# A change to a kernel

A Trainium2 kernel in raw Bass. Each change is traced through the code before it is run; then its result is given, and at the end why.

## The inputs

From the reference program:

~~~python
kernel_name = 'mk_hybrid_d1_jaxref_r4_a27b57'
~~~

The reference program's inputs, by name, type and shape:

~~~text
L0_attn_a_x: float32 [8, 512, 256]
L0_attn_a_Wq: float32 [256, 256]
L0_attn_a_Wkv: float32 [256, 256]
L0_attn_a_Wo: float32 [256, 256]
L0_attn_a_bo: float32 [256]
L0_attn_a_Wo0: float32 [256, 256]
L0_attn_a_bo0: float32 [256]
L0_attn_b_Wr: float32 [256, 256]
L0_attn_b_Wk: float32 [256, 256]
L0_attn_b_Wv: float32 [256, 256]
L0_attn_b_Wg: float32 [256, 256]
L0_attn_b_Wt: float32 [256, 256]
L0_attn_b_Wa: float32 [256, 256]
L0_attn_b_Wb: float32 [256, 256]
L0_attn_b_Wo: float32 [256, 256]
L0_attn_b_conv_w: float32 [256, 1, 4]
L0_attn_b_base_decay: float32 [256]
L0_attn_b_ln_weight: float32 [256]
L0_ffn_w_up: float32 [1024, 256]
L0_ffn_w_down: float32 [256, 1024]
~~~

## The kernel

This version passes the check below. Parts that the changes do not touch are left out, as marked.

~~~python
from contextlib import ExitStack
import numpy as np
import concourse.bass as bass
from concourse import mybir
F32 = mybir.dt.float32
F16 = mybir.dt.float16
BF16 = mybir.dt.bfloat16
ALU = mybir.AluOpType
ACT = mybir.ActivationFunctionType
AXX = mybir.AxisListType.X
B, L, D = 8, 512, 256
P = 128
H, HD = 16, 16
NT = L // P
KD = D // P
SEG = L // 8
FF = 1024
NF = FF // P
LANES = 16
WCH = D * FF // LANES // B
HI_X, HI_H = 2.0 ** 11, 2.0 ** 7
LN_EPS = 1e-5
STEPS = 8
RENORM = 4
CH = 64
NB = CH // STEPS
NCH = L // CH
QKK, QW, QKKA, QK, QV, QR, QG = range(7)
PAIRS = 7 * HD
PB = PAIRS // NB
def row(ap, n=HD):
    return ap.unsqueeze(1).to_broadcast([P, HD, n])
def col(ap, n=HD):
    return ap.unsqueeze(2).to_broadcast([P, n, HD])
def ij(ap):
    return ap.rearrange("p (i j) -> p i j", j=HD)
def build(nc, a_in, out):
    with ExitStack() as ctx:
        def sem(name):
            return ctx.enter_context(nc.semaphore(name))
        def sb(name, shape, dt=F32, where=ctx):
            return where.enter_context(nc.sbuf_tensor(name, shape, dt))
# ... lines 43 to 51 left out
        ident = sb("ident", [P, P])
# ... lines 53 to 60 left out
        bank = [ctx.enter_context(nc.psum_tensor(f"bank{i}", [P, 512], F32)) for i in range(8)]
# ... lines 62 to 90 left out
        V = sb("V", [P, NT, H, HD + 1], F32, mid)
# ... lines 92 to 107 left out
        late = ctx
        y = sb("y", [P, D], F32, late)
        yTs = sb("yTs", [P, KD, 3 + P], F32, late)
        yT = sb("yT", [P, 2, KD, 2, B, CH], F32, late)
        tm = sb("tm", [P, PB, 2, P // 2], F32, late)
        R = sb("R", [P, 2, CH, PAIRS], F32, late)
        stg = sb("stg", [P, STEPS, 5, HD], F32, late)
        U = sb("U", [P, 2, STEPS, HD * HD], F32, late)
        sg = sb("sg", [P, STEPS, HD], F32, late)
        sgh = sb("sgh", [P, CH + 1, HD], F32, late)
        lam = sb("lam", [P, HD], F32, late)
        xs = sb("xs", [P, 2, HD * HD], F32, late)
        wu = sb("wu", [P, HD * HD], F32, late)
        zz = sb("zz", [P, HD * HD], F32, late)
        kv = sb("kv", [P, HD * HD], F32, late)
        pn = sb("pn", [P, 2, HD], F32, late)
        small = sb("small", [P, 6, HD], F32, late)
        rt, kap, sgl, nl, rl, pl = (small[:, i, :] for i in range(6))
        wkk = sb("wkk", [P, 3, HD], F32, late)
        rs = sb("rs", [P, STEPS + CH, HD], F32, late)
        ov = sb("ov", [P, CH, HD], F32, late)
        ovs = sb("ovs", [P, 2, CH], F32, late)
        gos = sb("gos", [P, D], F32, late)
        go = sb("go", [P, 2, B, D], F32, late)
        fac = sb("fac", [P, CH, HD], F32, late)
# ... lines 133 to 137 left out
        ld_w, ld_c, ld_x0, ld_x, cst, ini = (sem(n) for n in "ld_w ld_c ld_x0 ld_x cst ini".split())
        w_ld, w_abs, w_scan, w_car, w_lan, w_cp, w_tree, w_thr, w_neg, w_q = (
            sem("w_" + n) for n in "ld abs scan car lan cp tree thr neg q".split())
        A = {n: sem("a_" + n) for n in (
            "bs ag ve sd rs xn xt xc pj rp zr v vs hiq lo qt qc kc s mx ex pt pc pv rd on ot oc op x1 x2").split()}
        F = {n: sem("f_" + n) for n in (
            "bs ag ve sd dn rs sc xn xt hi lo up g hh hl sq ss sm sr s1 s2 dnm x").split()}
        C = {n: sem("c_" + n) for n in (
            "bs mc ag ve sd rs nm yn yt yc hal yd cv x1 pj ev tr rc gt fn w1 w2 w3 w4 ka").split()}
        S = {n: sem("s_" + n) for n in (
            "u x sq pn rt sg kap z d k wu lam rsum rse stg wl pl sl sgc nl rl sl2").split()}
        O = {n: sem("o_" + n) for n in "f0 f1 f2 f3 ov os t1 t1c gs gt gc pr sq sd dn rs t x".split()}
        st_out = sem("st_out")
        def ffn_pe(pe, i):
            pe.wait_ge(w_q, 2)
            if i == 0:
                pe.wait_ge(A["x2"], B * NT)
            with pe.Fori(i * B, i * B + B) as b:
                pe.wait_ge(F["xn"], b * NT + (i * NT + NT))
                pe.wait_ge(F["sr"], b)
                for k in range(KD):
                    for u in range(NT):
                        last = pe.transpose(bank[k][:, u * P:(u + 1) * P], xn[:, u, k * P:(k + 1) * P], ident[:, :])
                    last.then_inc(F["xt"], 1)
                pe.wait_ge(F["hi"], b * KD + KD)
                pe.wait_ge(F["lo"], b * KD + KD)
                for n in range(NF + 1):
                    if n < NF:
                        if n >= 2:
                            pe.wait_ge(F["g"], b * NF + n - 1)
                        else:
                            pe.wait_ge(F["g"], b * NF)
                        for part in range(2):
                            for k in range(KD):
                                last = pe.matmul(bank[2 + n % 2][:, :], wup[:, k, n * P:(n + 1) * P], xh[:, part, k, :],
                                                 start=(part == 0 and k == 0), stop=(part == 1 and k == KD - 1))
                        last.then_inc(F["up"], 1)
                    if n >= 1:
                        e = n - 1
                        pe.wait_ge(F["hh"], b * NF + n)
                        pe.wait_ge(F["hl"], b * NF + n)
                        if e == 0:
                            pe.wait_ge(F["x"], b * NT)
                        for u in range(NT):
                            for part in range(2):
                                last = pe.matmul(bank[4 + u][:, 0:D], hh[:, e % 2, part, u * P:(u + 1) * P], wdn[:, e, :],
                                                 start=(e == 0 and part == 0), stop=(e == NF - 1 and part == 1))
                        last.then_inc(F["dnm"], 1)
                pe.wait_ge(F["ss"], b * NF + NF)
                for u in range(NT):
                    last = pe.matmul(bank[0][:, u:u + 1], ssq[:, (NF - 1) % 2, u * P:(u + 1) * P], ones[:, 0:1],
                                     start=True, stop=True, skip_group_check=True)
                last.then_inc(F["sm"], 1)
# ... lines 191 to 218 left out
        def recurrence_stats(dve, q, tile):
            dve.wait_ge(F["x"], q * NT)
            dve.wait_ge(C["ag"], q * NT)
            for u in range(NT):
                dve.bn_stats(st_b[:, u, :], x[:, bass.ds(tile + u, 1), :].squeeze(1)).then_inc(C["bs"], 1)
            dve.wait_ge(C["mc"], q)
            dve.wait_ge(C["bs"], q * NT + NT)
            dve.memset(pad[:, :], 0.0)
            for u in range(NT):
                dve.bn_aggr(mv_b[:, u, :], st_b[:, u, :]).then_inc(C["ag"], 1)
            dve.wait_ge(C["ag"], q * NT + NT)
            dve.tensor_copy(mean_b[:, bass.ds(tile, NT), :], mv_b[:, :, :]).then_inc(C["mc"], 1)
# ... lines 231 to 325 left out
        NCST, NINI = 12, 13
        def beside(n):
            return (n // 2 + 1 if n % 2 == 0 and n < 2 * NT - 2 else None,
                    n + 1 if -1 <= n < NCH - 1 else None,
                    n - 1 if 1 <= n <= NCH else None,
                    (n - 3) // 2 if n % 2 == 1 and n >= 3 else None)
        NLC, NLW = 16 * 8, 16 * (6 + B)
        @block.tensor
        def _(pe):
            pe.wait_ge(ld_c, NLC)
            pe.wait_ge(ini, 6)
            with pe.Fori(0, B) as b:
# ... lines 338 to 377 left out
                def heads(v):
                    return [2 * (4 * (v // 2) + i) + v % 2 for i in range(4)]
                for w in range(n_units + 4):
# ... lines 381 to 420 left out
                    if w >= 6 and v == 0:
                        pe.wait_ge(A["on"], b * NT + u + 1)
                        pe.wait_ge(A["oc"], b * NT + u)
                        for k in range(KD):
                            last = pe.transpose(bank[0][:, k * P:(k + 1) * P],
                                                o_a[:, k * 8:(k + 1) * 8, :].rearrange("p h d -> p (h d)"), ident[:, :])
                        last.then_inc(A["ot"], 1)
                    if w >= 6 and v == 1:
                        pe.wait_ge(A["oc"], b * NT + u + 1)
                        pe.wait_ge(A["x1"], b * NT + u)
                        parts = ((0, SEG, 0), (SEG, P, 1)) if u == 0 else ((0, P, 1),)
# ... lines 432 to 438 left out
            pe.wait_ge(A["ex"], B * 16)
            pe.transpose(bank[7][:, 0:2 * LANES], carry[:, 0:1].to_broadcast([2 * LANES, P]),
                         ident[0:2 * LANES, 0:2 * LANES]).then_inc(w_lan, 1)
            ffn_pe(pe, 0)
            pe.wait_ge(cst, NCST)
            pe.wait_ge(ini, NINI)
            pe.matmul(bank[0][:, 0:P], ident[:, :], U[:, 1, STEPS - 1, 0:P], start=True, stop=True).then_inc(S["rsum"], 1)
            def project(n, m, g):
                pc = beside(n)[1]
                if pc is None:
                    return
                pe.wait_ge(C["ev"], (pc * NB + m) * 4)
                for e in range(2):
                    for k in range(KD):
                        last = pe.matmul(bank[1 + g][:, e * PB * H:(e + 1) * PB * H],
                                         yT[:, (pc // 2) % 2, k, pc % 2, 4 * g + 2 * e:4 * g + 2 * e + 2, :
                                            ].rearrange("p w t -> p (w t)"),
                                         wcat[:, k, bass.ds(m * (PB * H), PB * H)],
                                         start=(k == 0), stop=(k == KD - 1), skip_group_check=True)
                last.then_inc(C["pj"], 1)
            for n in range(-2, NCH + 2):
# ... lines 460 to 468 left out
                with pe.Fori(0, NB // 2) as pair:
                    for half in range(2):
# ... lines 471 to 513 left out
                        if oc is not None:
                            pe.wait_ge(O["os"], oc * NB + m + 1)
                            pe.wait_ge(O["t1c"], oc * NB + m)
                            rows = (oc % 2) * CH
                            for e in range(2):
                                last = pe.matmul(bank[7][rows:rows + CH, e * P:(e + 1) * P], ovs[:, e, :], ident[:, :],
                                                 start=True, stop=True, skip_group_check=True)
                            last.then_inc(O["t1"], 1)
                        if 0 <= n < NCH:
                            pe.wait_ge(S["u"], n * CH + m * STEPS + STEPS)
                            pe.wait_ge(S["rse"], n * (NB + 1) + m + 1)
                            steps = U[:, half, :, :].rearrange("p t (i j) -> p t i j", j=HD)
                            for j in range(HD):
                                last = pe.matmul(bank[0][:, 0:P].rearrange("p (t i) -> p t i", i=HD),
                                                 ident[:, :], steps[:, :, :, j], start=(j == 0), stop=(j == HD - 1))
                            last.then_inc(S["rsum"], 1)
            ffn_pe(pe, 1)
        @block.scalar
        def _(act):
            act.wait_ge(A["ve"], 1)
            act.activation(sd[:, 0, :], vv[:, 0, :], ACT.Sqrt).then_inc(A["sd"], 1)
            with act.Fori(0, B) as b:
                for k in range(KD):
                    act.wait_ge(A["xt"], b * KD + k + 1)
                    act.activation(xnT[:, k, :], bank[k][:, :], ACT.Copy).then_inc(A["xc"], 1)
                act.wait_ge(A["pv"], b * 16)
                act.wait_ge(A["s"], b * 16)
                for u in range(NT + 1):
                    if u < NT:
                        act.wait_ge(A["zr"], b * NT + u + 1)
                        if u >= 2:
                            act.wait_ge(A["qt"], b * 2 * NT + 2 * (u - 1))
                        act.activation(V[:, u, :, 0:HD], zr[:, u % 2, 1, :, :], ACT.Copy).then_inc(A["v"], 1)
                        act.activation(qk4[:, u % 2, 0, :, 0:4:2, :],
                                       zr[:, u % 2, 0, :, :].unsqueeze(2).to_broadcast([P, H, 2, HD]),
                                       ACT.Copy).then_inc(A["hiq"], 1)
                        act.activation(qk4[:, u % 2, 1, :, 0:2, :],
                                       zr[:, u % 2, 1, :, :].unsqueeze(2).to_broadcast([P, H, 2, HD]),
                                       ACT.Copy).then_inc(A["hiq"], 1)
                    if u >= 1:
                        e = u - 1
                        act.wait_ge(A["qt"], b * 2 * NT + 2 * e + 1)
                        act.activation(qT[:, :, e * P:(e + 1) * P],
                                       bank[4][:, :].bitcast(F16).rearrange("p (h t) -> p h t", t=P),
                                       ACT.Copy).then_inc(A["qc"], 1)
                for w in range(NT * 4 + 3):
                    if w == 1:
# ... lines 561 to 598 left out
            def evacuate_pairs(n, m, g):
                pc = beside(n)[1]
                if pc is None:
                    return
                act.wait_ge(C["tr"], (pc * NB + m) * 2 + g + 1)
                act.activation(R[:, pc % 2, 0:CH, bass.ds(m * PB + g * (PB // 2), PB // 2)].rearrange("p t r -> p r t"),
                               bank[3 + g][:, 0:PB // 2 * CH].rearrange("p (r t) -> p r t", t=CH),
                               ACT.Copy).then_inc(C["rc"], 1)
            def normalise(n, m):
                yt = beside(n)[0]
                if yt is None:
                    return
                act.wait_ge(C["yt"], yt * B + m)
                act.activation(y[:, :], x[:, bass.ds(m * NT + yt, 1), :].squeeze(1), ACT.Identity,
                               bias=ln_b[:, 2, bass.ds(m * NT + yt, 1)],
                               scale=ln_b[:, 1, bass.ds(m * NT + yt, 1)]).then_inc(C["yn"], 1)
            def evacuate_features(n, m):
                yt, _, _, ot = beside(n)
                if yt is not None:
                    slot = (m % 4) * 2 + m // 4
                    act.wait_ge(C["yt"], yt * B + m + 1)
                    act.wait_ge(C["cv"], yt * B + m)
                    act.activation(yTs[:, :, 3:], bank[5][:, 0:D].rearrange("p (k t) -> p k t", t=P),
                                   ACT.Copy).then_inc(C["yc"], 1)
                    if yt >= 1:
                        act.activation(yTs[:, :, 0:3], yT[:, 1 - yt % 2, :, 1, bass.ds(slot, 1), CH - 3:].squeeze(2),
                                       ACT.Copy).then_inc(C["hal"], 1)
                    act.wait_ge(C["yc"], yt * B + m + 1)
                    act.activation(yT[:, yt % 2, :, :, bass.ds(slot, 1), :].squeeze(3),
                                   yTs[:, :, 3:].rearrange("p k (s t) -> p k s t", t=CH), ACT.Copy).then_inc(C["yd"], 1)
                if ot is not None:
                    act.wait_ge(O["gt"], ot * B + m + 1)
                    act.wait_ge(O["pr"], ot * B + m)
                    act.activation(goT[:, :, :], bank[5][:, 0:D].rearrange("p (k t) -> p k t", t=P),
                                   ACT.Copy).then_inc(O["gc"], 1)
            def stage_outputs(n, m):
                oc = beside(n)[2]
                if oc is not None:
                    act.wait_ge(O["ov"], oc + 1)
                    act.wait_ge(O["t1"], oc * NB + m)
                    act.activation(ovs[:, :, :], ov[:, :, bass.ds(m * 2, 2)].rearrange("p t e -> p e t"),
                                   ACT.Copy).then_inc(O["os"], 1)
            def stage_batch(n, m):
                ot = beside(n)[3]
                if ot is not None:
                    act.wait_ge(O["gt"], ot * B + m)
                    act.activation(gos[:, :], go[:, ot % 2, bass.ds(m, 1), :].squeeze(1), ACT.Copy).then_inc(O["gs"], 1)
            def evacuate_outputs(n, m):
                oc = beside(n)[2]
                if oc is None:
                    return
                act.wait_ge(O["t1"], oc * NB + m + 1)
                rows = (oc % 2) * CH
                act.activation(go[rows:rows + CH, (oc // 2) % 2, :, :].rearrange("p b (h i) -> p (b h) i", i=HD)[
                    :, :, bass.ds(m * 2, 2)].rearrange("p q i -> p i q"),
                    bank[7][rows:rows + CH, 0:2 * P].rearrange("p (i q) -> p i q", i=2), ACT.Copy).then_inc(O["t1c"], 1)
            def output_rms(n, m, part):
                ot = beside(n)[3]
                if ot is None:
                    return
                i = ot * B + m
                if part == 0:
                    act.wait_ge(O["pr"], i + 1)
                    act.wait_ge(O["dn"], i)
                    act.activation(osq[:, :], bank[6][:, 0:D], ACT.Square, accum_out=oss[:, 0, 0:1]).then_inc(O["sq"], 1)
                else:
                    act.wait_ge(O["sq"], i + 1)
                    act.activation(oss[:, 1, 0:1], oss[:, 0, 0:1], ACT.Sqrt, scale=1.0 / D).then_inc(O["sd"], 1)
            for n in range(-2, NCH + 2):
                yt, pc, oc, ot = beside(n)
                running = 0 <= n < NCH
                if 1 <= n <= NCH:
                    act.wait_ge(S["nl"], n)
                    act.activation(rl, nl, ACT.Sqrt, scale=1.0 / HD).then_inc(S["rl"], 1)
                if running:
                    par = n % 2
                    act.wait_ge(C["rc"], (n + 1) * NB * 2)
                    wv = R[:, par, 0:CH, QW * HD:(QW + 1) * HD]
                    act.activation(wv, wv, ACT.Exp).then_inc(C["w1"], 1)
                    act.wait_ge(C["w1"], n + 1)
                    act.activation(wv, wv, ACT.Exp, scale=-1.0).then_inc(C["w2"], 1)
                    rg = R[:, par, 0:CH, QR * HD:]
                    act.activation(rg, rg, ACT.Exp, scale=-1.0).then_inc(C["gt"], 1)
                if 1 <= n <= NCH:
                    act.wait_ge(S["rsum"], 1 + n * NB)
                    act.activation(rs[:, CH:, :], bank[0][:, 0:P].rearrange("p (t i) -> p t i", i=HD),
                                   ACT.Copy).then_inc(S["rse"], 1)
                if running:
                    act.wait_ge(C["w4"], n + 1)
                    act.wait_ge(C["ka"], n + 1)
                    for g in range(2):
                        act.activation(stg[:, g * RENORM:(g + 1) * RENORM, :, :].rearrange("p t q i -> p t (q i)"),
                                       R[:, par, g * RENORM:(g + 1) * RENORM, 0:5 * HD], ACT.Copy).then_inc(S["stg"], 1)
                if running:
                    act.activation(warm[:, :], ones[:, 0:1], ACT.Sqrt)
                if yt is not None and yt >= 1:
                    act.wait_ge(C["yd"], yt * B)
                    act.wait_ge(C["hal"], max(yt - 2, 0) * B)
                    act.wait_ge(C["pj"], max(yt - 1, 0) * 4 * NB)
                if oc is not None:
                    act.wait_ge(O["gs"], max(oc // 2 - 1, 0) * B)
                if ot is not None:
                    act.wait_ge(O["t1c"], (2 * ot + 2) * NB)
                if pc is not None and pc >= 2:
                    act.wait_ge(O["ov"], pc - 1)
                with act.Fori(0, NB // 2) as pair:
                    for half in range(2):
# ... lines 706 to 718 left out
                        else:
                            t0 = act.snap(n * CH + m * STEPS)
                            ahead = act.snap((m + 1) % NB * STEPS)
                            for j in range(STEPS):
                                act.wait_ge(S["pn"], t0 + (j + 1))
                                act.activation(rt, pn[:, 1, :], ACT.Sqrt, scale=1.0 / HD).then_inc(S["rt"], 1)
                                if j == 0:
                                    normalise(n, m)
                                    stage_batch(n, m)
                                if j == 2:
                                    evacuate_projection(n, m, 0)
                                if j == 3:
                                    evacuate_features(n, m)
                                    act.wait_ge(S["rsum"], n * NB + m + 1)
                                    act.activation(rs[:, bass.ds(m * STEPS, STEPS), :],
                                                   bank[0][:, 0:P].rearrange("p (t i) -> p t i", i=HD),
                                                   ACT.Copy).then_inc(S["rse"], 1)
                                if j == 4:
                                    act.wait_ge(S["u"], t0 + RENORM)
                                    act.activation(stg[:, 0:RENORM, :, :].rearrange("p t q i -> p t (q i)"),
                                                   R[:, par, bass.ds(ahead, RENORM), 0:5 * HD],
                                                   ACT.Copy).then_inc(S["stg"], 1)
                                    evacuate_projection(n, m, 1)
                                if j == 5:
                                    stage_outputs(n, m)
                                    output_rms(n, m, 0)
# ... lines 745 to 747 left out
                                if j == 7:
                                    evacuate_pairs(n, m, 1)
                                    evacuate_outputs(n, m)
                                act.wait_ge(S["u"], t0 + (j + 1))
                                act.activation(xs[:, 1, :], U[:, half, j, :], ACT.Square).then_inc(S["sq"], 1)
                                if j == STEPS - 1:
                                    act.activation(stg[:, RENORM:, :, :].rearrange("p t q i -> p t (q i)"),
                                                   R[:, par, bass.ds(ahead + RENORM, RENORM), 0:5 * HD],
                                                   ACT.Copy).then_inc(S["stg"], 1)
                                    act.activation(sgh[:, bass.ds(m * STEPS, STEPS), :], sg[:, :, :],
                                                   ACT.Copy).then_inc(S["sgc"], 1)
            ffn_act(act, 1)
        @block.vector
        def _(dve):
            dve.memset(ones[:, :], 1.0).then_inc(cst, 1)
            dve.memset(V[:, :, :, :], 1.0).then_inc(ini, 1)
            dve.memset(Vs[:, :, :, :], 0.0).then_inc(ini, 1)
            dve.memset(kT[:, :, 0:SEG], 0.0).then_inc(ini, 1)
            dve.memset(carry[:, :], 0.0).then_inc(w_car, 1)
            dve.wait_ge(ld_c, NLC)
            for half, full in ((identh[:, :], ident[:, :]), (identb[:, :], ident[:, :]), (mask[:, :, :], mask_f[:, :, :])):
                dve.tensor_copy(half, full).then_inc(ini, 1)
            dve.wait_ge(ld_x0, 16)
            dve.wait_ge(ini, 6)
            def layernorm_stats(b, tile):
                for u in range(NT):
                    dve.bn_stats(st[:, u, :], x[:, bass.ds(tile + u, 1), :].squeeze(1)).then_inc(A["bs"], 1)
                dve.wait_ge(A["bs"], b * NT + NT)
                dve.memset(pad[:, :], 0.0)
                for u in range(NT):
                    dve.bn_aggr(mv[:, u, :], st[:, u, :]).then_inc(A["ag"], 1)
                dve.wait_ge(A["ag"], b * NT + NT)
                dve.tensor_scalar(vv[:, 0, :], mv[:, :, 1], LN_EPS, None, ALU.add).then_inc(A["ve"], 1)
            def layernorm_apply(b, tile):
                dve.wait_ge(A["sd"], b + 1)
                dve.reciprocal(rstd[:, :], sd[:, 0, :]).then_inc(A["rs"], 1)
                dve.wait_ge(A["rs"], b + 1)
                dve.wait_ge(A["xt"], b * KD)
                for u in range(NT):
                    dve.tensor_scalar(xn[:, u, :], x[:, bass.ds(tile + u, 1), :].squeeze(1), mv[:, u, 0:1],
                                      rstd[:, u:u + 1], ALU.subtract, ALU.mult).then_inc(A["xn"], 1)
# ... lines 789 to 874 left out
            for tap in range(4):
                for k in range(KD):
                    dve.tensor_scalar(dconv[:, tap, k, :], ident[:, :], conv[:, k, tap:tap + 1], 0.1,
                                      ALU.mult, ALU.mult).then_inc(cst, 1)
            dve.wait_ge(cst, 9)
            for k in range(KD):
                dve.tensor_tensor(dconv[:, 3, k, :], dconv[:, 3, k, :], ident[:, :], ALU.add).then_inc(cst, 1)
            dve.tensor_tensor(stack[:, :], ident[:, 0:CH], ident[:, CH:], ALU.add).then_inc(cst, 1)
            dve.wait_ge(w_lan, 1)
            dve.tensor_copy(lsum[:, :, :], bank[7][:, 0:2 * LANES].rearrange("p (w l) -> p w l", l=LANES)).then_inc(w_cp, 1)
            dve.wait_ge(w_cp, 1)
            for n, half in enumerate((8, 4, 2, 1)):
                if n:
                    dve.wait_ge(w_tree, n)
                dve.tensor_tensor(lsum[:, :, 0:half], lsum[:, :, 0:half], lsum[:, :, half:2 * half],
                                  ALU.add).then_inc(w_tree, 1)
            dve.wait_ge(w_tree, 4)
            for s, sign in enumerate((0.5, -0.5)):
                dve.tensor_scalar(thr[:, s, :], lsum[:, :, 0], sign / (D * FF), None, ALU.mult).then_inc(w_thr, 1)
            dve.wait_ge(w_thr, 2)
            for w, dst in enumerate((wup, wdn)):
# ... lines 896 to 899 left out
                dve.scalar_tensor_tensor(dst[:, :, :].rearrange("p k n -> p (k n)"), wraw[:, w, :], thr[:, 0, w:w + 1],
                                         wneg[:, :], ALU.is_gt, ALU.subtract).then_inc(w_q, 1)
            dve.wait_ge(A["x2"], B * NT)
            dve.wait_ge(A["xn"], B * NT + NT)
            ffn_dve(dve, 0)
            recurrence_stats(dve, B, (B - 1) * NT)
            dve.memset(U[:, :, :, :], 0.0).then_inc(ini, 1)
            dve.memset(sg[:, :, :], 1.0 / LN_EPS).then_inc(ini, 1)
            dve.memset(lam[:, :], 1.0).then_inc(ini, 1)
            dve.memset(xs[:, 1, :], 0.0).then_inc(ini, 1)
            dve.memset(warm[:, :], 0.0).then_inc(ini, 1)
            dve.memset(tm[:, :, :, :], 0.0).then_inc(ini, 1)
            dve.memset(yTs[:, :, 0:3], 0.0).then_inc(ini, 1)
            dve.wait_ge(C["mc"], B + 1)
            dve.tensor_scalar(ln_b[:, 0, :], mean_b[:, :, 1], LN_EPS, None, ALU.add).then_inc(C["ve"], 1)
            dve.wait_ge(C["sd"], 1)
            dve.reciprocal(ln_b[:, 1, :], ln_b[:, 1, :]).then_inc(C["rs"], 1)
            dve.wait_ge(C["rs"], 1)
            dve.scalar_tensor_tensor(ln_b[:, 2, :], mean_b[:, :, 0], -1.0, ln_b[:, 1, :], ALU.mult, ALU.mult).then_inc(C["nm"], 1)
            dve.wait_ge(ini, NINI)
            def add_convolution(n, m):
                yt = beside(n)[0]
                if yt is None:
                    return
                dve.wait_ge(C["cv"], yt * B + m + 1)
                xt = x[:, bass.ds(m * NT + yt, 1), :].squeeze(1)
                dve.tensor_tensor(xt, xt, bank[6][:, 0:D], ALU.add).then_inc(C["x1"], 1)
            def add_output(n, m, part):
                ot = beside(n)[3]
                if ot is None:
                    return
                i = ot * B + m
                if part == 0:
                    dve.wait_ge(O["sd"], i + 1)
                    dve.tensor_scalar(oss[:, 2, 0:1], oss[:, 1, 0:1], 1e-6, None, ALU.add).then_inc(O["dn"], 1)
                elif part == 1:
                    dve.wait_ge(O["dn"], i + 1)
                    dve.reciprocal(oss[:, 2, 0:1], oss[:, 2, 0:1]).then_inc(O["rs"], 1)
                elif part == 2:
                    dve.wait_ge(O["rs"], i + 1)
                    dve.wait_ge(O["x"], i)
                    dve.scalar_tensor_tensor(otmp[:, :], bank[6][:, 0:D], oss[:, 2, 0:1], ln_w[:, :],
                                             ALU.mult, ALU.mult).then_inc(O["t"], 1)
                else:
                    dve.wait_ge(O["t"], i + 1)
                    xt = x[:, bass.ds(m * NT + ot, 1), :].squeeze(1)
                    dve.tensor_tensor(xt, xt, otmp[:, :], ALU.add).then_inc(O["x"], 1)
            for n in range(-2, NCH + 2):
                running = 0 <= n < NCH
                if 1 <= n <= NCH:
                    dve.wait_ge(S["sq"], n * CH)
                    dve.tensor_reduce(nl, ij(xs[:, 1, :]), AXX, ALU.add).then_inc(S["nl"], 1)
                if running:
                    par = n % 2
                if 1 <= n <= NCH:
                    dve.wait_ge(S["rl"], n)
                    dve.wait_ge(S["sgc"], n * NB)
                    dve.scalar_tensor_tensor(sgh[:, CH, :], sg[:, STEPS - 1, :], LN_EPS, rl, ALU.mult,
                                             ALU.add).then_inc(S["sl2"], 1)
                if 1 <= n <= NCH:
                    dve.wait_ge(O["f1"], n)
                    dve.wait_ge(S["sl2"], n)
                    dve.tensor_tensor(fac[:, :, :], fac[:, :, :], sgh[:, 1:CH + 1, :], ALU.mult).then_inc(O["f2"], 1)
                    dve.wait_ge(O["f2"], n)
                    dve.reciprocal(fac[:, 0:CH // 2, :], fac[:, 0:CH // 2, :]).then_inc(O["f3"], 1)
                if running:
                    wv = R[:, par, 0:CH, QW * HD:(QW + 1) * HD]
                    dve.wait_ge(C["w3"], n + 1)
                    dve.tensor_scalar(wv, wv, 0.01, 0.99, ALU.max, ALU.min).then_inc(C["w4"], 1)
                if 1 <= n <= NCH:
                    dve.reciprocal(fac[:, CH // 2:, :], fac[:, CH // 2:, :]).then_inc(O["f3"], 1)
                if not running:
                    with dve.Fori(0, NB) as m:
                        add_convolution(n, m)
                        for part in range(4):
                            add_output(n, m, part)
                    continue
                with dve.Fori(0, NB // 2) as pair:
                    for half in range(2):
                        m = pair * 2 + half
                        t0 = dve.snap(n * CH + m * STEPS)
                        r0 = dve.snap(n * (2 * NB) + m * 2)
                        s0 = dve.snap(n * (2 * NB + 2) + m * 2)
                        for j in range(STEPS):
                            pj, g = (j - 1) % STEPS, j // RENORM
                            ren = j % RENORM == 0
                            t1 = t0 + (j + 1)
                            kk, w_, kka, k_, v_ = (stg[:, j, i, :] for i in range(5))
                            u = ij(U[:, half if j else 1 - half, pj, :])
                            if ren:
                                dve.wait_ge(S["stg"], s0 + (g + 1))
                                dve.wait_ge(S["lam"], r0 + g)
                                dve.tensor_tensor(wkk[:, :, :], stg[:, j, QW:QK + 1, :],
                                                  lam[:, :].unsqueeze(1).to_broadcast([P, 3, HD]), ALU.mult).then_inc(S["wl"], 1)
                                w_ = wkk[:, 0, :]
                                k_ = wkk[:, 2, :]
                            dve.wait_ge(S["u"], t0 + j)
                            dve.tensor_tensor(ij(xs[:, 0, :]), u, row(kk), ALU.mult).then_inc(S["x"], 1)
                            if ren:
                                dve.wait_ge(S["wl"], r0 + (g + 1))
                            dve.tensor_tensor(ij(wu[:, :]), u, col(w_), ALU.mult).then_inc(S["wu"], 1)
                            dve.wait_ge(S["x"], t1)
                            dve.wait_ge(S["sq"], t0 + j)
                            dve.tensor_reduce(pn[:, :, :].rearrange("p a i -> p (a i)"),
                                              xs[:, :, :].rearrange("p a (i j) -> p (a i) j", j=HD), AXX,
                                              ALU.add).then_inc(S["pn"], 1)
                            if j == 6:
                                add_convolution(n, m)
                            if j == 7:
                                add_output(n, m, 2)
                            dve.wait_ge(S["pn"], t1)
                            p_ = pn[:, 0, :]
                            if ren:
                                dve.tensor_tensor(pl, p_, lam[:, :], ALU.mult).then_inc(S["pl"], 1)
                                dve.wait_ge(S["pl"], r0 + (g + 1))
                                p_ = pl
                            dve.tensor_tensor(ij(zz[:, :]), col(p_), row(kka), ALU.mult).then_inc(S["z"], 1)
                            dve.wait_ge(S["rt"], t1)
                            if j % RENORM == 1:
                                dve.wait_ge(S["sl"], r0 + (g + 1))
                            dve.scalar_tensor_tensor(sg[:, j, :], sgl if j % RENORM == 1 else sg[:, pj, :], LN_EPS, rt,
                                                     ALU.mult, ALU.add).then_inc(S["sg"], 1)
                            dve.wait_ge(S["sg"], t1)
                            s_ = sg[:, j, :]
                            dve.tensor_tensor(kap, s_, k_, ALU.mult).then_inc(S["kap"], 1)
                            dve.wait_ge(S["z"], t1)
                            dve.wait_ge(S["wu"], t1)
                            dve.tensor_tensor(wu[:, :], wu[:, :], zz[:, :], ALU.subtract).then_inc(S["d"], 1)
                            dve.wait_ge(S["kap"], t1)
                            dve.tensor_tensor(ij(kv[:, :]), col(kap), row(v_), ALU.mult).then_inc(S["k"], 1)
                            if ren:
                                dve.tensor_tensor(sgl, s_, lam[:, :], ALU.mult).then_inc(S["sl"], 1)
                            if j % RENORM == RENORM - 1:
                                dve.reciprocal(lam[:, :], sg[:, j, :]).then_inc(S["lam"], 1)
                            if j == 7:
                                add_output(n, m, 3)
                            dve.wait_ge(S["k"], t1)
                            dve.wait_ge(S["d"], t1)
                            if j == 0:
                                dve.wait_ge(S["rsum"], n * NB + m)
                                dve.wait_ge(S["sgc"], n * NB + m)
                            dve.tensor_tensor(U[:, half, j, :], wu[:, :], kv[:, :], ALU.add).then_inc(S["u"], 1)
                            if j == 6:
                                add_output(n, m, 0)
                            if j == 6:
                                add_output(n, m, 1)
            ffn_dve(dve, 1)
        @block.gpsimd
        def _(pool):
            def a_times_kk(n):
                pool.wait_ge(C["rc"], n * NB * 2 + -(-(QKKA + 1) * HD // PB) * 2)
                kka = R[:, n % 2, 0:CH, QKKA * HD:(QKKA + 1) * HD]
                pool.tensor_tensor(kka, kka, R[:, n % 2, 0:CH, QKK * HD:(QKK + 1) * HD], ALU.mult).then_inc(C["ka"], 1)
            def w_times_decay(n):
                wv = R[:, n % 2, 0:CH, QW * HD:(QW + 1) * HD]
                pool.wait_ge(C["w2"], n + 1)
                pool.tensor_tensor(wv, wv, decay[:, :].unsqueeze(1).to_broadcast([P, CH, HD]), ALU.mult).then_inc(C["w3"], 1)
            a_times_kk(0)
            pool.wait_ge(C["fn"], 1)
            w_times_decay(0)
            for n in range(1, NCH + 1):
                e_rg = R[:, (n - 1) % 2, 0:CH, QR * HD:]
                pool.wait_ge(C["gt"], n)
                pool.tensor_scalar(e_rg, e_rg, 1.0, None, ALU.add).then_inc(O["f0"], 1)
                pool.wait_ge(O["f0"], n)
                if n >= 2:
                    pool.wait_ge(O["ov"], n - 1)
                pool.tensor_tensor(fac[:, :, :], e_rg[:, :, 0:HD], e_rg[:, :, HD:], ALU.mult).then_inc(O["f1"], 1)
                if n < NCH:
                    a_times_kk(n)
                    w_times_decay(n)
                pool.wait_ge(O["f3"], n * 2)
                pool.wait_ge(S["rse"], n * (NB + 1))
                if n >= 2:
                    pool.wait_ge(O["os"], (n - 1) * NB)
                pool.tensor_tensor(ov[:, :, :], rs[:, STEPS:, :], fac[:, :, :], ALU.mult).then_inc(O["ov"], 1)
def constants():
    eye = np.eye(P, dtype=np.float32)
    m = np.zeros((P, 2, P), np.float32)
    q = np.arange(P)[:, None] % SEG
    k = np.arange(P)[None, :]
    m[:, 1, :] = np.where((k >= SEG) & (k - SEG > q), -(2.0 ** 120), 0.0)
    m[:, 0, :] = m[:, 1, :]
    m[0:SEG, 0, 0:SEG] = -(2.0 ** 120)
    inv = (1.0 / np.float32(10000.0) ** (np.arange(0, HD, 2, dtype=np.float32) / np.float32(HD))).astype(np.float32)
    ang = np.arange(L, dtype=np.float32)[:, None] * inv[None, :]
    cos = np.cos(ang.astype(np.float64))
    sin = np.sin(ang.astype(np.float64))
    t = np.zeros((L, 2, 2, HD))
    for w, scale in enumerate((HD ** -0.5, 1.0)):
        t[:, 0, w, :] = np.concatenate([cos, cos], -1) * scale
        t[:, 1, w, :] = np.concatenate([-sin, sin], -1) * scale
    t = t.reshape(NT, P, 2, 2, HD).transpose(1, 0, 2, 3, 4)
    return {"c_ident": eye, "c_mask": m, "c_rope": np.ascontiguousarray(t.astype(np.float32))}
# ... lines 1094 to 1106 left out
def kernel(**inputs):
# ... lines 1108 to 1111 left out
    for name, a in {**layout(inputs), **constants()}.items():
        a = np.ascontiguousarray(a)
        arrays["in_" + name] = a
        args[name] = nc.dram_tensor("in_" + name, a.shape, mybir.dt.from_np(a.dtype), kind="ExternalInput").ap()
    out = nc.dram_tensor("out_x", (B, L, D), F32, kind="ExternalOutput").ap()
# ... lines 1117 to 1120 left out
~~~

## The check

Each version is built for the chip and then run in the instruction-level simulator with its race detector on. The run must end, and the outputs must be finite and agree with the reference within bounds. A version can fail by a data race, a semaphore race, a deadlock, NaN or inf, wrong values, a read of memory that it has not written, or a refusal by the build. The simulator fills memory that was never written with NaN and refuses most reads of bytes that still belong to an earlier tile.

## Change 1, to the kernel above

~~~diff
--- before.py
+++ after.py
@@ -111,19 +111,22 @@
         yT = sb("yT", [P, 2, KD, 2, B, CH], F32, late)
         tm = sb("tm", [P, PB, 2, P // 2], F32, late)
         R = sb("R", [P, 2, CH, PAIRS], F32, late)
+        kkp = bank[0][:, 256:384].rearrange("p (t j) -> p t j", j=HD)
+        kv0 = sb("kv0", [P, 2, HD * HD], F32, late)
         stg = sb("stg", [P, STEPS, 5, HD], F32, late)
         U = sb("U", [P, 2, STEPS, HD * HD], F32, late)
         sg = sb("sg", [P, STEPS, HD], F32, late)
         sgh = sb("sgh", [P, CH + 1, HD], F32, late)
-        lam = sb("lam", [P, HD], F32, late)
         xs = sb("xs", [P, 2, HD * HD], F32, late)
         wu = sb("wu", [P, HD * HD], F32, late)
-        zz = sb("zz", [P, HD * HD], F32, late)
+        zz = bank[0][:, 0:HD * HD]
+        lam = bank[0][:, 384:400]
+        rsum = bank[7][:, 256:384]
         kv = sb("kv", [P, HD * HD], F32, late)
         pn = sb("pn", [P, 2, HD], F32, late)
-        small = sb("small", [P, 6, HD], F32, late)
-        rt, kap, sgl, nl, rl, pl = (small[:, i, :] for i in range(6))
-        wkk = sb("wkk", [P, 3, HD], F32, late)
+        small = sb("small", [P, 5, HD], F32, late)
+        rt, sgl, nl, rl, pl = (small[:, i, :] for i in range(5))
+        wkk = sb("wkk", [P, 1, HD], F32, late)
         rs = sb("rs", [P, STEPS + CH, HD], F32, late)
         ov = sb("ov", [P, CH, HD], F32, late)
         ovs = sb("ovs", [P, 2, CH], F32, late)
@@ -145,7 +148,7 @@
         C = {n: sem("c_" + n) for n in (
             "bs mc ag ve sd rs nm yn yt yc hal yd cv x1 pj ev tr rc gt fn w1 w2 w3 w4 ka").split()}
         S = {n: sem("s_" + n) for n in (
-            "u x sq pn rt sg kap z d k wu lam rsum rse stg wl pl sl sgc nl rl sl2").split()}
+            "u x sq pn rt sg z d k wu lam rsum rse stg kp k0 wl pl sl sgc nl rl sl2").split()}
         O = {n: sem("o_" + n) for n in "f0 f1 f2 f3 ov os t1 t1c gs gt gc pr sq sd dn rs t x".split()}
         st_out = sem("st_out")
         def ffn_pe(pe, i):
@@ -442,7 +445,7 @@
             ffn_pe(pe, 0)
             pe.wait_ge(cst, NCST)
             pe.wait_ge(ini, NINI)
-            pe.matmul(bank[0][:, 0:P], ident[:, :], U[:, 1, STEPS - 1, 0:P], start=True, stop=True).then_inc(S["rsum"], 1)
+            pe.matmul(rsum, ident[:, :], U[:, 1, STEPS - 1, 0:P], start=True, stop=True).then_inc(S["rsum"], 1)
             def project(n, m, g):
                 pc = beside(n)[1]
                 if pc is None:
@@ -522,9 +525,11 @@
                         if 0 <= n < NCH:
                             pe.wait_ge(S["u"], n * CH + m * STEPS + STEPS)
                             pe.wait_ge(S["rse"], n * (NB + 1) + m + 1)
+                            if oc is not None:
+                                pe.wait_ge(O["t1c"], oc * NB + m + 1)
                             steps = U[:, half, :, :].rearrange("p t (i j) -> p t i j", j=HD)
                             for j in range(HD):
-                                last = pe.matmul(bank[0][:, 0:P].rearrange("p (t i) -> p t i", i=HD),
+                                last = pe.matmul(rsum.rearrange("p (t i) -> p t i", i=HD),
                                                  ident[:, :], steps[:, :, :, j], start=(j == 0), stop=(j == HD - 1))
                             last.then_inc(S["rsum"], 1)
             ffn_pe(pe, 1)
@@ -681,11 +686,12 @@
                     act.activation(rg, rg, ACT.Exp, scale=-1.0).then_inc(C["gt"], 1)
                 if 1 <= n <= NCH:
                     act.wait_ge(S["rsum"], 1 + n * NB)
-                    act.activation(rs[:, CH:, :], bank[0][:, 0:P].rearrange("p (t i) -> p t i", i=HD),
+                    act.activation(rs[:, CH:, :], rsum.rearrange("p (t i) -> p t i", i=HD),
                                    ACT.Copy).then_inc(S["rse"], 1)
                 if running:
                     act.wait_ge(C["w4"], n + 1)
                     act.wait_ge(C["ka"], n + 1)
+                    act.wait_ge(S["k0"], n * (CH + 1))
                     for g in range(2):
                         act.activation(stg[:, g * RENORM:(g + 1) * RENORM, :, :].rearrange("p t q i -> p t (q i)"),
                                        R[:, par, g * RENORM:(g + 1) * RENORM, 0:5 * HD], ACT.Copy).then_inc(S["stg"], 1)
@@ -731,7 +737,7 @@
                                     evacuate_features(n, m)
                                     act.wait_ge(S["rsum"], n * NB + m + 1)
                                     act.activation(rs[:, bass.ds(m * STEPS, STEPS), :],
-                                                   bank[0][:, 0:P].rearrange("p (t i) -> p t i", i=HD),
+                                                   rsum.rearrange("p (t i) -> p t i", i=HD),
                                                    ACT.Copy).then_inc(S["rse"], 1)
                                 if j == 4:
                                     act.wait_ge(S["u"], t0 + RENORM)
@@ -905,7 +911,7 @@
             recurrence_stats(dve, B, (B - 1) * NT)
             dve.memset(U[:, :, :, :], 0.0).then_inc(ini, 1)
             dve.memset(sg[:, :, :], 1.0 / LN_EPS).then_inc(ini, 1)
-            dve.memset(lam[:, :], 1.0).then_inc(ini, 1)
+            dve.memset(lam, 1.0).then_inc(ini, 1)
             dve.memset(xs[:, 1, :], 0.0).then_inc(ini, 1)
             dve.memset(warm[:, :], 0.0).then_inc(ini, 1)
             dve.memset(tm[:, :, :, :], 0.0).then_inc(ini, 1)
@@ -944,6 +950,9 @@
                     dve.wait_ge(O["t"], i + 1)
                     xt = x[:, bass.ds(m * NT + ot, 1), :].squeeze(1)
                     dve.tensor_tensor(xt, xt, otmp[:, :], ALU.add).then_inc(O["x"], 1)
+            def kk_rows(g):
+                dve.tensor_copy(kkp[:, g * RENORM:(g + 1) * RENORM, :],
+                                stg[:, g * RENORM:(g + 1) * RENORM, QKK, :]).then_inc(S["kp"], 1)
             for n in range(-2, NCH + 2):
                 running = 0 <= n < NCH
                 if 1 <= n <= NCH:
@@ -968,12 +977,20 @@
                     dve.tensor_scalar(wv, wv, 0.01, 0.99, ALU.max, ALU.min).then_inc(C["w4"], 1)
                 if 1 <= n <= NCH:
                     dve.reciprocal(fac[:, CH // 2:, :], fac[:, CH // 2:, :]).then_inc(O["f3"], 1)
+                    dve.wait_ge(O["f3"], n * 2)
+                    dve.wait_ge(S["rse"], n * (NB + 1))
+                    if n >= 2:
+                        dve.wait_ge(O["os"], (n - 1) * NB)
+                    dve.tensor_tensor(ov[:, :, :], rs[:, STEPS:, :], fac[:, :, :], ALU.mult).then_inc(O["ov"], 1)
                 if not running:
                     with dve.Fori(0, NB) as m:
                         add_convolution(n, m)
                         for part in range(4):
                             add_output(n, m, part)
                     continue
+                dve.wait_ge(S["stg"], n * (2 * NB + 2) + 1)
+                dve.wait_ge(S["kp"], n * (2 * NB + 1))
+                kk_rows(0)
                 with dve.Fori(0, NB // 2) as pair:
                     for half in range(2):
                         m = pair * 2 + half
@@ -984,20 +1001,15 @@
                             pj, g = (j - 1) % STEPS, j // RENORM
                             ren = j % RENORM == 0
                             t1 = t0 + (j + 1)
-                            kk, w_, kka, k_, v_ = (stg[:, j, i, :] for i in range(5))
+                            kka = stg[:, j, QKKA, :]
                             u = ij(U[:, half if j else 1 - half, pj, :])
                             if ren:
+                                dve.wait_ge(S["kp"], r0 + (g + (n + 1)))
                                 dve.wait_ge(S["stg"], s0 + (g + 1))
                                 dve.wait_ge(S["lam"], r0 + g)
-                                dve.tensor_tensor(wkk[:, :, :], stg[:, j, QW:QK + 1, :],
-                                                  lam[:, :].unsqueeze(1).to_broadcast([P, 3, HD]), ALU.mult).then_inc(S["wl"], 1)
-                                w_ = wkk[:, 0, :]
-                                k_ = wkk[:, 2, :]
+                                dve.tensor_tensor(wkk[:, 0, :], stg[:, j, QW, :], lam, ALU.mult).then_inc(S["wl"], 1)
                             dve.wait_ge(S["u"], t0 + j)
-                            dve.tensor_tensor(ij(xs[:, 0, :]), u, row(kk), ALU.mult).then_inc(S["x"], 1)
-                            if ren:
-                                dve.wait_ge(S["wl"], r0 + (g + 1))
-                            dve.tensor_tensor(ij(wu[:, :]), u, col(w_), ALU.mult).then_inc(S["wu"], 1)
+                            dve.tensor_tensor(ij(xs[:, 0, :]), u, row(kkp[:, j, :]), ALU.mult).then_inc(S["x"], 1)
                             dve.wait_ge(S["x"], t1)
                             dve.wait_ge(S["sq"], t0 + j)
                             dve.tensor_reduce(pn[:, :, :].rearrange("p a i -> p (a i)"),
@@ -1010,10 +1022,13 @@
                             dve.wait_ge(S["pn"], t1)
                             p_ = pn[:, 0, :]
                             if ren:
-                                dve.tensor_tensor(pl, p_, lam[:, :], ALU.mult).then_inc(S["pl"], 1)
+                                dve.tensor_tensor(pl, p_, lam, ALU.mult).then_inc(S["pl"], 1)
                                 dve.wait_ge(S["pl"], r0 + (g + 1))
                                 p_ = pl
-                            dve.tensor_tensor(ij(zz[:, :]), col(p_), row(kka), ALU.mult).then_inc(S["z"], 1)
+                            dve.tensor_tensor(ij(zz), col(p_), row(kka), ALU.mult).then_inc(S["z"], 1)
+                            if j % RENORM == RENORM - 1:
+                                dve.wait_ge(S["stg"], s0 + (g + 2))
+                                kk_rows((g + 1) % 2)
                             dve.wait_ge(S["rt"], t1)
                             if j % RENORM == 1:
                                 dve.wait_ge(S["sl"], r0 + (g + 1))
@@ -1021,16 +1036,18 @@
                                                      ALU.mult, ALU.add).then_inc(S["sg"], 1)
                             dve.wait_ge(S["sg"], t1)
                             s_ = sg[:, j, :]
-                            dve.tensor_tensor(kap, s_, k_, ALU.mult).then_inc(S["kap"], 1)
+                            if ren:
+                                dve.tensor_tensor(sgl, s_, lam, ALU.mult).then_inc(S["sl"], 1)
                             dve.wait_ge(S["z"], t1)
                             dve.wait_ge(S["wu"], t1)
-                            dve.tensor_tensor(wu[:, :], wu[:, :], zz[:, :], ALU.subtract).then_inc(S["d"], 1)
-                            dve.wait_ge(S["kap"], t1)
-                            dve.tensor_tensor(ij(kv[:, :]), col(kap), row(v_), ALU.mult).then_inc(S["k"], 1)
+                            dve.tensor_tensor(zz, wu[:, :], zz, ALU.subtract).then_inc(S["d"], 1)
                             if ren:
-                                dve.tensor_tensor(sgl, s_, lam[:, :], ALU.mult).then_inc(S["sl"], 1)
+                                dve.wait_ge(S["sl"], r0 + (g + 1))
+                                s_ = sgl
+                            dve.wait_ge(S["k0"], t1 + n)
+                            dve.tensor_tensor(ij(kv[:, :]), col(s_), ij(kv0[:, j % 2, :]), ALU.mult).then_inc(S["k"], 1)
                             if j % RENORM == RENORM - 1:
-                                dve.reciprocal(lam[:, :], sg[:, j, :]).then_inc(S["lam"], 1)
+                                dve.reciprocal(lam, sg[:, j, :]).then_inc(S["lam"], 1)
                             if j == 7:
                                 add_output(n, m, 3)
                             dve.wait_ge(S["k"], t1)
@@ -1038,7 +1055,7 @@
                             if j == 0:
                                 dve.wait_ge(S["rsum"], n * NB + m)
                                 dve.wait_ge(S["sgc"], n * NB + m)
-                            dve.tensor_tensor(U[:, half, j, :], wu[:, :], kv[:, :], ALU.add).then_inc(S["u"], 1)
+                            dve.tensor_tensor(U[:, half, j, :], zz, kv[:, :], ALU.add).then_inc(S["u"], 1)
                             if j == 6:
                                 add_output(n, m, 0)
                             if j == 6:
@@ -1054,25 +1071,45 @@
                 wv = R[:, n % 2, 0:CH, QW * HD:(QW + 1) * HD]
                 pool.wait_ge(C["w2"], n + 1)
                 pool.tensor_tensor(wv, wv, decay[:, :].unsqueeze(1).to_broadcast([P, CH, HD]), ALU.mult).then_inc(C["w3"], 1)
+            def outer_product(j):
+                pool.tensor_tensor(ij(kv0[:, j % 2, :]), col(stg[:, j, QK, :]), row(stg[:, j, QV, :]),
+                                   ALU.mult).then_inc(S["k0"], 1)
             a_times_kk(0)
             pool.wait_ge(C["fn"], 1)
             w_times_decay(0)
-            for n in range(1, NCH + 1):
-                e_rg = R[:, (n - 1) % 2, 0:CH, QR * HD:]
-                pool.wait_ge(C["gt"], n)
-                pool.tensor_scalar(e_rg, e_rg, 1.0, None, ALU.add).then_inc(O["f0"], 1)
-                pool.wait_ge(O["f0"], n)
-                if n >= 2:
-                    pool.wait_ge(O["ov"], n - 1)
-                pool.tensor_tensor(fac[:, :, :], e_rg[:, :, 0:HD], e_rg[:, :, HD:], ALU.mult).then_inc(O["f1"], 1)
-                if n < NCH:
-                    a_times_kk(n)
-                    w_times_decay(n)
-                pool.wait_ge(O["f3"], n * 2)
-                pool.wait_ge(S["rse"], n * (NB + 1))
-                if n >= 2:
-                    pool.wait_ge(O["os"], (n - 1) * NB)
-                pool.tensor_tensor(ov[:, :, :], rs[:, STEPS:, :], fac[:, :, :], ALU.mult).then_inc(O["ov"], 1)
+            pool.wait_ge(ini, NINI)
+            for n in range(NCH + 1):
+                if n >= 1:
+                    e_rg = R[:, (n - 1) % 2, 0:CH, QR * HD:]
+                    pool.wait_ge(C["gt"], n)
+                    pool.tensor_scalar(e_rg, e_rg, 1.0, None, ALU.add).then_inc(O["f0"], 1)
+                    pool.wait_ge(O["f0"], n)
+                    if n >= 2:
+                        pool.wait_ge(O["ov"], n - 1)
+                    pool.tensor_tensor(fac[:, :, :], e_rg[:, :, 0:HD], e_rg[:, :, HD:], ALU.mult).then_inc(O["f1"], 1)
+                    if n < NCH:
+                        a_times_kk(n)
+                        w_times_decay(n)
+                if n == NCH:
+                    continue
+                pool.wait_ge(S["stg"], n * (2 * NB + 2) + 1)
+                pool.wait_ge(S["k0"], n * (CH + 1))
+                outer_product(0)
+                with pool.Fori(0, NB // 2) as pair:
+                    for half in range(2):
+                        t0 = pool.snap(n * CH + (pair * 2 + half) * STEPS)
+                        r0 = pool.snap(n * (2 * NB) + (pair * 2 + half) * 2)
+                        s0 = pool.snap(n * (2 * NB + 2) + (pair * 2 + half) * 2)
+                        for j in range(STEPS):
+                            ren, g = j % RENORM == 0, j // RENORM
+                            if ren:
+                                pool.wait_ge(S["wl"], r0 + (g + 1))
+                            pool.wait_ge(S["u"], t0 + j)
+                            pool.tensor_tensor(ij(wu[:, :]), ij(U[:, half if j else 1 - half, (j - 1) % STEPS, :]),
+                                               col(wkk[:, 0, :] if ren else stg[:, j, QW, :]), ALU.mult).then_inc(S["wu"], 1)
+                            if j % RENORM == RENORM - 1:
+                                pool.wait_ge(S["stg"], s0 + (g + 2))
+                            outer_product((j + 1) % STEPS)
 def constants():
     eye = np.eye(P, dtype=np.float32)
     m = np.zeros((P, 2, P), np.float32)
~~~

### Trace

1. Hunks in the diff's order.
 - Allocations: `kkp`, `zz` and `lam` become bank 0 views (columns 256:384, 0:256, 384:400). `rsum` is bank 7 columns 256:384. `kv0` is new. `small` goes to 5 rows, `wkk` to 1. `kap` goes.
 - Semaphores: `kap` out, `kp` and `k0` in.
 - PE: both rsum matmuls target bank 7, with an added `t1c` wait.
 - ACT: rsum is read from bank 7, and a `S["k0"]` wait is added before the chunk-top stg copies.
 - DVE: `kk_rows`, `ov` moved here, `wu` and the outer product removed, `zz` updated in place.
 - Pool: `outer_product` and the `wu` product inside a step loop; `ov` removed.

2. Operand legality. The Trainium skill (PSUM page) says a VectorE instruction may take one tensor input from PSUM, and GpSimd none. `wkk`: stg and lam, one. `x`: U and kkp, one. `pl` and `sgl`: one each. `d`: wu and zz, one. `U`: zz and kv, one. `kv` reads sg or sgl with kv0, none. All PSUM writes are fp32. Pool touches U, stg, wkk, wu and kv0, all SBUF. Widths: 256+128+16 = 400 of 512 columns. Legal.

3. Does another engine touch bank 0 during the recurrence? Printed PE work uses banks `1 + g` and 7, ACT reads 3+g, 5, 6 and 7. Some PE lines (460-468, 471-513) are left out. The old rsum was in bank 0; now every printed recurrence access to it is DVE's.
 Before it: `memset(lam, 1.0)` follows `ffn_dve(0)` and `recurrence_stats`, which waits `F["x"]` ≥ 32, the last residual adds. The body of ffn_act is left out. PE's last bank 0 write feeds the scale of those adds.
 After it: `ffn_pe(1)` at b=8 waits `F["xn"]` ≥ 32+8 = 40, which rests on the `ffn_dve(1)` work behind the recurrence on DVE's FIFO. Its body is left out, and nothing printed contradicts this.

4. Bank 7. ffn_pe(0) wrote `bank[4 + u]`, so bank 7 at u=3. The initial rsum matmul waits `ini` 13, whose last increments come after that `F["x"]` wait. Closed.
 PE t1(m) against ACT's rsum read: t1(m) waits `O["os"]` ≥ oc*8+m+1, raised at j=5 of block m, behind the j=3 rsum copy on strict-FIFO ACT. At m=0, the chunk-top copy also precedes it.
 PE rsum(m) against ACT's t1 read: the added `t1c` ≥ oc*8+m+1 is raised at j=7. For n=0 no t1 exists; for n=8 no rsum matmul exists.
 `start=True` clears bits across the bank, but t1 is single matmuls and the 16 rsum matmuls are consecutive, so no open group is broken.
 Cycle? rsum(m) needs evacuation at j=7, which needs t1(m), which needs os at j=5. t1(m) is ahead of rsum(m) on PE. No cycle.

5. `stg` counts: 18 per chunk. Block m starts with s0+2 available, where s0 = 18n+2m. ACT raises s0+3 at j=4, s0+4 at j=7. DVE and Pool at j=3 wait s0+2 (rows 4:8 of this block, loaded at j=7 of the previous one); at j=7 they wait s0+3 (rows 0:4 of the next). ACT's j=4 copy, with the j=4 `pn` wait ahead of it, needs nothing of DVE past step 4, so no cycle. At m=7 `ahead` wraps to row 0 of the same chunk: real data, replaced at the next chunk top.

6. `kp` counts: 1+16 per chunk. n=0, m=0: top 1, g=0 waits 1; j=3 gives 2, g=1 waits 0+1+1=2. n=3, m=4: r0=56; g=0 waits 60, produced 51+1+8=60. n=7, m=7, g=1: r0=126, waits 135; produced 119+1+14+1=135. Rows 4:8 are rewritten at j=3 after the last block's reads, rows 0:4 at j=7 after x(7), already waited.

7. `k0` counts: 65 per chunk. DVE waits t1+n: chunk 0 step 0 waits 1; chunk 3 step 20 waits 192+21+3=216, produced 195+21; chunk 7 step 63 waits 448+64+7=519 of 520. WAR on kv0: at step j Pool writes slot (j+1)%2, read by DVE in step j-1. Pool first waits `S["u"]` t0+j, and u(j-1) waited its k. At a chunk top slot 0 was last read at step 62, and `k0` ≥ 65n orders the rewrite. Closed.

8. Could ACT overwrite stg under a late reader? At j=4, rows 0:4: Pool's wu(0..3) precede u(t0+4), and DVE waited kp and k0 at step 0. At j=7, rows 4:8: u(t0+8) covers wu and the outer products; kp at j=4 covers kk_rows(1). At the chunk top, Pool's wrapped outer_product(0) is covered by the new `S["k0"]` ≥ 65n. DVE's wrapped kk_rows(0) is covered by `C["w4"]`, a later DVE instruction in strict FIFO.

9. `wu` and `wkk`. Pool writes wu(j) after u(t0+j), which waited d(j-1), the last reader. U[half,j] is written after d, which waited wu ≥ t1, so Pool has read U[j-1]. wkk at a ren step is rewritten four steps after Pool's read; `wl` r0+g+1 guards its read. Removing DVE's own `wl` wait is fine because the consumer moved with it. zz in place: d waits z; the next z follows the wait for u(t0+j), which covers its reader. lam is rewritten at j=3 or 7 after `wl`, `pl` and `sl` readers have finished.

10. Values. Old ren: kap = s·(k·lam), then kap⊗v. New: sgl = s·lam, times (k⊗v), after the `sl` wait. Same up to rounding. Non-ren steps use s·(k⊗v). `sg` at j%4==1 still reads sgl. wu = u·col(w·lam) and wu−zz are unchanged.

11. `ov` on DVE. It waits `f3` 2n, `rse` 9n and `os`. ACT issues the chunk-top rse before waiting `w4`, and DVE issues w4 before ov. DVE's w3 wait needs Pool's w_times_decay(n), ahead of Pool's chunk loop. No cycle. Pool's rewrite of fac waits ov n-1. ACT's rs rewrite at block 1 follows `O["ov"]` n at the loop top, or for n=7 stage_outputs at m=0. R's reuse has the same ov wait.

12. Pool's first wu and kv0 writes follow `ini` 13. The late area grows 2048−1024−64−64−128 = 768 bytes per partition. The total cannot be formed; growth is small.

13. Weighing: no fault follows from a printed line. The riskiest access is rsum sharing bank 7 with t1, closed by the added `pe.wait_ge(O["t1c"], oc * NB + m + 1)` and the existing os wait. Next is the wrapped stg read, closed by `act.wait_ge(S["k0"], n * (CH + 1))`. What remains is the left-out PE and ffn lines and space. The forecast is a pass.

Verdict before the run: it passes the check (chance of passing: 85 in 100).

### Result

The version passed the check. It also gave the right result on a Trainium2 chip.

## Why change 1 passed

A near version failed with a data race:

~~~text
PsumBankConflict: PSUM bank conflict (core 0): DVE READ(bank0) and the earlier Activation WRITE(bank0) both use PSUM bank 0, partitions 0-31, and nothing orders them: the earlier instruction is Activation instruction #1010 and engine DVE is only synchronized with Activation instructions through #1009.
Prior Instruction I-3183 : ACT Activation out=[dt.float32@bank0_set+192:[[512, 128], [1, 64]]] in=[dt.float32@R_set+448:[[14336, 128], [112, 4], [1, 16]], 0, 1, 0] func=ActivationFunctionType.Copy  update:S[s_kp]++1
[cut]
~~~

From that version to this one (the hunks that bear on the fault; 5 others are left out):

~~~diff
--- before.py
+++ after.py
@@ -112,5 +112,5 @@
         tm = sb("tm", [P, PB, 2, P // 2], F32, late)
         R = sb("R", [P, 2, CH, PAIRS], F32, late)
-        kkp = bank[0][:, 128:256].rearrange("p (t j) -> p t j", j=HD)
+        kkp = bank[0][:, 256:384].rearrange("p (t j) -> p t j", j=HD)
         kv0 = sb("kv0", [P, 2, HD * HD], F32, late)
         stg = sb("stg", [P, STEPS, 5, HD], F32, late)
@@ -118,13 +118,14 @@
         sg = sb("sg", [P, STEPS, HD], F32, late)
         sgh = sb("sgh", [P, CH + 1, HD], F32, late)
-        lam = sb("lam", [P, HD], F32, late)
         xs = sb("xs", [P, 2, HD * HD], F32, late)
         wu = sb("wu", [P, HD * HD], F32, late)
-        zz = bank[6][:, 256:512]
-        kv = bank[0][:, 256:512]
+        zz = bank[0][:, 0:HD * HD]
+        lam = bank[0][:, 384:400]
+        rsum = bank[7][:, 256:384]
+        kv = sb("kv", [P, HD * HD], F32, late)
         pn = sb("pn", [P, 2, HD], F32, late)
-        small = sb("small", [P, 6, HD], F32, late)
-        rt, kap, sgl, nl, rl, pl = (small[:, i, :] for i in range(6))
-        wkk = sb("wkk", [P, 3, HD], F32, late)
+        small = sb("small", [P, 5, HD], F32, late)
+        rt, sgl, nl, rl, pl = (small[:, i, :] for i in range(5))
+        wkk = sb("wkk", [P, 1, HD], F32, late)
         rs = sb("rs", [P, STEPS + CH, HD], F32, late)
         ov = sb("ov", [P, CH, HD], F32, late)
@@ -445,5 +446,5 @@
             pe.wait_ge(cst, NCST)
             pe.wait_ge(ini, NINI)
-            pe.matmul(bank[0][:, 0:P], ident[:, :], U[:, 1, STEPS - 1, 0:P], start=True, stop=True).then_inc(S["rsum"], 1)
+            pe.matmul(rsum, ident[:, :], U[:, 1, STEPS - 1, 0:P], start=True, stop=True).then_inc(S["rsum"], 1)
             def project(n, m, g):
                 pc = beside(n)[1]
@@ -525,7 +526,9 @@
                             pe.wait_ge(S["u"], n * CH + m * STEPS + STEPS)
                             pe.wait_ge(S["rse"], n * (NB + 1) + m + 1)
+                            if oc is not None:
+                                pe.wait_ge(O["t1c"], oc * NB + m + 1)
                             steps = U[:, half, :, :].rearrange("p t (i j) -> p t i j", j=HD)
                             for j in range(HD):
-                                last = pe.matmul(bank[0][:, 0:P].rearrange("p (t i) -> p t i", i=HD),
+                                last = pe.matmul(rsum.rearrange("p (t i) -> p t i", i=HD),
                                                  ident[:, :], steps[:, :, :, j], start=(j == 0), stop=(j == HD - 1))
                             last.then_inc(S["rsum"], 1)
@@ -684,5 +687,5 @@
                 if 1 <= n <= NCH:
                     act.wait_ge(S["rsum"], 1 + n * NB)
-                    act.activation(rs[:, CH:, :], bank[0][:, 0:P].rearrange("p (t i) -> p t i", i=HD),
+                    act.activation(rs[:, CH:, :], rsum.rearrange("p (t i) -> p t i", i=HD),
                                    ACT.Copy).then_inc(S["rse"], 1)
                 if running:
@@ -691,6 +694,4 @@
                     act.wait_ge(S["k0"], n * (CH + 1))
                     for g in range(2):
-                        act.activation(kkp[:, g * RENORM:(g + 1) * RENORM, :],
-                                       R[:, par, g * RENORM:(g + 1) * RENORM, 0:HD], ACT.Copy).then_inc(S["kp"], 1)
                         act.activation(stg[:, g * RENORM:(g + 1) * RENORM, :, :].rearrange("p t q i -> p t (q i)"),
                                        R[:, par, g * RENORM:(g + 1) * RENORM, 0:5 * HD], ACT.Copy).then_inc(S["stg"], 1)
@@ -737,10 +738,8 @@
                                     act.wait_ge(S["rsum"], n * NB + m + 1)
                                     act.activation(rs[:, bass.ds(m * STEPS, STEPS), :],
-                                                   bank[0][:, 0:P].rearrange("p (t i) -> p t i", i=HD),
+                                                   rsum.rearrange("p (t i) -> p t i", i=HD),
                                                    ACT.Copy).then_inc(S["rse"], 1)
                                 if j == 4:
                                     act.wait_ge(S["u"], t0 + RENORM)
-                                    act.activation(kkp[:, 0:RENORM, :], R[:, par, bass.ds(ahead, RENORM), 0:HD],
-                                                   ACT.Copy).then_inc(S["kp"], 1)
                                     act.activation(stg[:, 0:RENORM, :, :].rearrange("p t q i -> p t (q i)"),
                                                    R[:, par, bass.ds(ahead, RENORM), 0:5 * HD],
@@ -759,6 +758,4 @@
                                 act.activation(xs[:, 1, :], U[:, half, j, :], ACT.Square).then_inc(S["sq"], 1)
                                 if j == STEPS - 1:
-                                    act.activation(kkp[:, RENORM:, :], R[:, par, bass.ds(ahead + RENORM, RENORM), 0:HD],
-                                                   ACT.Copy).then_inc(S["kp"], 1)
                                     act.activation(stg[:, RENORM:, :, :].rearrange("p t q i -> p t (q i)"),
                                                    R[:, par, bass.ds(ahead + RENORM, RENORM), 0:5 * HD],
@@ -954,4 +951,7 @@
                     xt = x[:, bass.ds(m * NT + ot, 1), :].squeeze(1)
                     dve.tensor_tensor(xt, xt, otmp[:, :], ALU.add).then_inc(O["x"], 1)
+            def kk_rows(g):
+                dve.tensor_copy(kkp[:, g * RENORM:(g + 1) * RENORM, :],
+                                stg[:, g * RENORM:(g + 1) * RENORM, QKK, :]).then_inc(S["kp"], 1)
             for n in range(-2, NCH + 2):
                 running = 0 <= n < NCH
@@ -989,4 +989,7 @@
                             add_output(n, m, part)
                     continue
+                dve.wait_ge(S["stg"], n * (2 * NB + 2) + 1)
+                dve.wait_ge(S["kp"], n * (2 * NB + 1))
+                kk_rows(0)
                 with dve.Fori(0, NB // 2) as pair:
                     for half in range(2):
@@ -1002,8 +1005,8 @@
                             u = ij(U[:, half if j else 1 - half, pj, :])
                             if ren:
-                                dve.wait_ge(S["kp"], s0 + (g + 1))
+                                dve.wait_ge(S["kp"], r0 + (g + (n + 1)))
                                 dve.wait_ge(S["stg"], s0 + (g + 1))
                                 dve.wait_ge(S["lam"], r0 + g)
-                                dve.tensor_tensor(wkk[:, 0, :], stg[:, j, QW, :], lam[:, :], ALU.mult).then_inc(S["wl"], 1)
+                                dve.tensor_tensor(wkk[:, 0, :], stg[:, j, QW, :], lam, ALU.mult).then_inc(S["wl"], 1)
                             dve.wait_ge(S["u"], t0 + j)
                             dve.tensor_tensor(ij(xs[:, 0, :]), u, row(kkp[:, j, :]), ALU.mult).then_inc(S["x"], 1)
~~~

The easiest place to break was PSUM bank 0. Disjoint columns do not help, because the Trainium skill's PSUM page makes two engines in one bank and quadrant a collision, and the message applies the same rule.

In the near version ACT wrote `kkp` at columns 128:256 of bank 0. The named write, `bank0_set+192` from `R_set+448` (4 rows of 112), is the chunk-top copy with g=1. DVE had waited only for `S["kp"]` and `S["stg"]` at `s0 + (g + 1)`. The second of these reaches the g=0 `stg` copy, which fits "only synchronized ... through #1009". DVE's read, likely `row(kkp[:, j, :])` at j=0, could then overlap #1010. The columns differed and the bank was the same.

Here `kk_rows` makes that copy on DVE, and `zz` and `lam` are also used by DVE alone. `rsum` leaves bank 0, so every printed recurrence access to that bank is DVE's, and DVE's waits, among them those on `kp`, `z`, `d`, `lam`, `u` and `x`, order them.

Bank 7 now holds `rsum` beside the t1 outputs. PE's rsum matmuls wait for ACT's read through `pe.wait_ge(O["t1c"], oc * NB + m + 1)`. PE's t1 matmuls wait for `O["os"]`, which ACT raises at j=5, behind its j=3 `rsum` copy. The version without the t1c wait: not run.

The trace in hindsight. The forecast was right. Step 3 decided it by finding bank 0 used by DVE alone in the printed recurrence, and step 4 closed bank 7. The recounts hold: `kp` 60 and 135, `k0` 216 and 519 of 520, `stg` 18 per chunk, growth 768 bytes. 

Step 3 rested on left-out PE lines and on the bodies of ffn_act and ffn_dve, and said so; step 12 could not form the space total. The passing build and race check settle both doubts for the simulator, and the reported chip run gave the right result. Step 13 ranked bank 7 as riskiest, while the near version failed in bank 0, which step 3 had already closed.

To carry over. When a change moves recurrence scratch into PSUM, list per bank every engine that touches it, whatever the columns, and find a wait for each cross-engine pair, or keep the bank to one engine.
